# A change to a kernel

A Trainium2 kernel in raw Bass. Each change is traced through the code before it is run; then its result is given, and at the end why.

## The inputs

From the reference program:

~~~python
kernel_name = 'mk_seq_postln_d2_jaxref_r8_3eb1c5'
~~~

The reference program's inputs, by name, type and shape:

~~~text
L0_attn_x: float32 [16, 256, 128]
L0_attn_norm_scale: float32 [128]
L0_attn_wq: float32 [128, 16, 64]
L0_attn_wk: float32 [128, 16, 64]
L0_attn_wv: float32 [128, 16, 64]
L0_attn_w_out: float32 [16, 64, 128]
L0_attn_b_out: float32 [128]
L0_ffn_router_w: float32 [128, 8]
L0_ffn_router_b: float32 [8]
L0_ffn_sw1: float32 [128, 256]
L0_ffn_sb1: float32 [256]
L0_ffn_sw2: float32 [256, 128]
L0_ffn_sb2: float32 [128]
L0_ffn_rw1: float32 [8, 128, 256]
L0_ffn_rb1: float32 [8, 256]
L0_ffn_rw2: float32 [8, 256, 128]
L0_ffn_rb2: float32 [8, 128]
L1_attn_Wqkv: float32 [384, 128]
L1_attn_Wproj: float32 [128, 128]
L1_attn_bproj: float32 [128]
L1_ffn_router_w: float32 [8, 128]
L1_ffn_w1: float32 [8, 512, 128]
L1_ffn_w2: float32 [8, 128, 512]
~~~

## The kernel

This version passes the check below. Parts that the changes do not touch are left out, as marked.

~~~python
import concourse.bass as bass
from concourse import mybir
from contextlib import ExitStack
F32 = mybir.dt.float32
ALU = mybir.AluOpType
ACT = mybir.ActivationFunctionType
AX = mybir.AxisListType
P = 128
ROWS, S, D = 16, 256, 128
NT = S // P
H, DH = 16, 64
HP = H // 2
E = 8
HID0, HID1 = 256, 512
M0, M1 = HID0 // P, HID1 // P
NH1, DH1 = 16, 8
LN_EPS, RMS_EPS = 1e-5, 1e-6
FIRST, LAST = 2, ROWS - 2
FILL_B = {(0, 0): ["WT0"], (0, 1): ["D0p0", "D0p1"], (1, 0): ["D0p2"], (1, 1): ["D0p3", "D0base"],
          (2, 1): ["X2T"], (3, 0): ["LQ0", "LQ1"]}
FILL_C = {(2, 0): ["D1e0"], (2, 1): ["D1e1"], (3, 1): ["D1e2"], (4, 0): ["D1e3"], (5, 0): ["D1e4"],
          (6, 0): ["D1e5"]}
def fill_units(it, s, place):
    b, c = 1 <= it <= ROWS, 2 <= it <= ROWS + 1
    return (FILL_B.get((s, place), []) if b else []) + (FILL_C.get((s, place), []) if c else [])
def pe_units(it):
    a, b, c, nxt = it < ROWS, 1 <= it <= ROWS, 2 <= it <= ROWS + 1, it < ROWS - 1
    order = []
    rings = {"A": ["A0", "A1"], "F": ["F0", "F1"], "G": ["F0", "F1", "T0", "T1"]}
    turn = {k: 0 for k in rings}
    def put(ring, *names, on=True):
        for name in names if on else ():
            banks = rings.get(ring, [ring])
            order.append((name, banks[turn.get(ring, 0) % len(banks)]))
            if ring in turn:
                turn[ring] += 1
    put("A", "QK0", "V0", on=a)
    put("S0", "S0", on=a)
    put("S1", "S1", on=a)
    put("A", "QK1", "V1", "V2", "V3", on=a)
    for s in range(HP):
        put("S0", f"S{2 * s + 2}", on=a and s + 1 < HP)
        put("S1", f"S{2 * s + 3}", on=a and s + 1 < HP)
        put("A", f"O{s - 1}", on=a and s >= 1)
        put("F", *fill_units(it, s, 0))
        put("T0", f"T{2 * s}", on=a)
        put("T1", f"T{2 * s + 1}", on=a)
        put("A", f"QK{s + 2}", on=a and s + 2 < HP)
        put("F", *fill_units(it, s, 1))
    put("A", f"O{HP - 1}", on=a)
    put("F", "D1e6", on=c)
    put("A", "OUT", on=a)
    put("F", "D1e7", on=c)
    put("F", "AOT", "PROJ", on=b)
    put("A", "X1T", "R0", on=a)
    put("G", *[f"U0_{u}" for u in range(E + 1)], on=a)
    put("F", "X3T", "R1", on=b)
    put("G", *[f"U1_{u}" for u in range(2 * E - 4)], on=b)
    put("A", "HT", on=nxt)
    put("G", *[f"U1_{u}" for u in range(2 * E - 4, 2 * E)], on=b)
    return order
PRE = [("HT", "A0")]
BANKS = ["S0", "S1", "T0", "T1", "A0", "A1", "F0", "F1"]
def count_units(it):
    seen = {k: 0 for k in BANKS}
    for units in [PRE] + [pe_units(i) for i in range(it)]:
        for _, bank in units:
            seen[bank] += 1
    return seen
class Iteration:
    def __init__(self, it, step, banks):
        self.it, self.step, self.banks = it, step, banks
        self.a, self.b, self.c = it < ROWS, 1 <= it <= ROWS, 2 <= it <= ROWS + 1
        self.next = it < ROWS - 1
        seen, self.nth = count_units(it), {}
        self.per = {k: 0 for k in BANKS}
        for name, bank in pe_units(it):
            seen[bank] += 1
            self.per[bank] += 1
            self.nth[name] = (bank, seen[bank])
    def at(self, lag, per, k):
        return (self.it - lag) * per + k + self.step * per
    def fill(self, name, before=0):
        bank, n = self.nth[name]
        return self.banks[bank][1], n - before + self.step * self.per[bank]
    def drain(self, name, before=0):
        bank, n = self.nth[name]
        return self.banks[bank][2], n - before + self.step * self.per[bank]
    def bank(self, name):
        return self.banks[self.nth[name][0]][0]
class Before(Iteration):
    def __init__(self, banks):
        self.it, self.step, self.banks = -1, 0, banks
        self.a = self.b = self.c = False
        self.next = True
        self.nth, self.per = {"HT": ("A0", 1)}, {k: 0 for k in BANKS}
def transformer_blocks(nc, x_in, norm_scale, wq_in, wk_in, wv_in, wo_in, b_out_in,
# ... lines 98 to 100 left out
    with ctx:
        def sb(name, *shape):
            return ctx.enter_context(nc.sbuf_tensor(name, list(shape), F32))
        def sem(name):
            return ctx.enter_context(nc.semaphore(name))
        wq, wk, wv = (sb(n, P, H * DH) for n in ("wq", "wk", "wv"))
        wo = sb("wo", P, HP, D)
        nscale = sb("nscale", P, 1)
        b_out = sb("b_out", P, 1, D)
        bproj = sb("bproj", P, 1, D)
        router0 = sb("router0", P, E)
        router0_b = sb("router0_b", P, 1, E)
        router1 = sb("router1", P, E)
        up0 = sb("up0", P, E + 1, HID0)
        up0_b = sb("up0_b", P, E + 1, M0)
        down0 = sb("down0", P, E + 1, M0, D)
        down0_b = sb("down0_b", E + 1, D)
        wqkv1 = sb("wqkv1", P, 3 * D)
        wproj = sb("wproj", P, D)
        up1 = sb("up1", P, E, HID1)
        down1 = sb("down1", P, E, M1, D)
# ... lines 122 to 139 left out
        y1 = sb("y1", P, NT, D)
        x1 = sb("x1", P, NT, D)
        x1T = sb("x1T", P, S)
# ... lines 143 to 145 left out
        x2_plus = sb("x2_plus", P, NT, D)
# ... lines 147 to 156 left out
        aoT = sb("aoT", P, S)
        y3 = sb("y3", P, NT, D)
        x3 = sb("x3", P, NT, D)
        x3T = sb("x3T", P, S)
        hid1 = sb("hid1", P, E, M1, S)
        y4 = sb("y4", P, NT, D)
# ... lines 163 to 174 left out
        var_eps = [sb(f"var_eps{i}", P, NT) for i in range(4)]
        std_inv = [sb(f"std_inv{i}", P, NT) for i in range(4)]
        banks = {}
        for n in BANKS:
            t = ctx.enter_context(nc.psum_tensor(f"bank_{n}", [P, 512], F32))
            banks[n] = (t, sem(f"filled_{n}"), sem(f"drained_{n}"))
        w_loaded = sem("w_loaded")
        consts_ready = sem("consts_ready")
        wq_scaled = sem("wq_scaled")
        x_loaded = sem("x_loaded")
        sq_ready = sem("sq_ready")
        rms_ready = sem("rms_ready")
        h_ready = sem("h_ready")
        xplus_ready = sem("xplus_ready")
        probs_ready = sem("probs_ready")
        max_ready = sem("max_ready")
        stats_ready = [sem(f"stats_ready{i}") for i in range(4)]
        std_ready = [sem(f"std_ready{i}") for i in range(4)]
        ln_ready = [sem(f"ln_ready{i}") for i in range(4)]
        shifted_ready = [sem(f"shifted_ready{i}") for i in range(2)]
        rexp_ready = [sem(f"rexp_ready{i}") for i in range(2)]
        gates_ready = sem("gates_ready")
        x2plus_ready = sem("x2plus_ready")
        score_ready = sem("score_ready")
        exp1_ready = sem("exp1_ready")
        prod_ready = sem("prod_ready")
        pv1_ready = sem("pv1_ready")
        ao_ready = sem("ao_ready")
        stored = sem("stored")
        def run(eng, body, before=None):
            if before:
                before(Before(banks))
            for it in range(FIRST):
                body(Iteration(it, 0, banks))
            with eng.Fori(0, LAST - FIRST + 1) as step:
                body(Iteration(FIRST, step, banks))
            for it in range(LAST + 1, ROWS + 2):
                body(Iteration(it, 0, banks))
        def settled(eng, step):
            eng.drain()
        def head_pairs(t, hs):
            full = [P, hs.stop - hs.start, NH1, DH1]
            return (qkv1[:, t, hs, 0, :].rearrange("p h (a d) -> p h a d", a=1).broadcast_to(full),
                    qkv1[:, t, :, 1, :].rearrange("p (a g) d -> p a g d", a=1).broadcast_to(full))
        n_loads = [0]
        block = ctx.enter_context(nc.Block())
        @block.sync
        def _(sp):
            def load(dst, src):
                sp.dma_start(dst, src).then_inc(w_loaded, 16)
                n_loads[0] += 16
            def load_x(row):
                sp.dma_start(x_row[:], x_in[row, :, :].rearrange("(t p) d -> p t d", p=P)).then_inc(x_loaded, 16)
            def replicate(src, n):
                return bass.AP(src.tensor, src.offset, [[0, P], [1, n]])
            load_x(0)
            sp.dma_start(nscale[:], norm_scale.rearrange("(p a) -> p a", a=1)).then_inc(stored, 16)
            for dst, src in ((wv, wv_in), (wq, wq_in), (wk, wk_in)):
                load(dst[:], src.rearrange("d h e -> d (h e)"))
            load(wo[:], wo_in.rearrange("h e d -> (h e) d").rearrange("(s p) d -> p s d", p=P))
            load(b_out[:, 0, :], replicate(b_out_in, D))
            load(bproj[:, 0, :], replicate(bproj_in, D))
            load(router0_b[:, 0, :], replicate(router0_b_in, E))
            load(router0[:], router0_in)
            load(router1[:], router1_in)
            load(up0[:, 0:E, :], rw1_in.rearrange("e d h -> d e h"))
            load(up0[:, E, :], sw1_in)
            load(up0_b[:, 0:E, :], rb1_in)
            load(up0_b[:, E, :], sb1_in)
            load(down0[:, 0:E, :, :].rearrange("p e k d -> p (e k) d"), rw2_in.rearrange("e h d -> (e h) d").rearrange("(k p) d -> p k d", p=P))
            load(down0[:, E, :, :], sw2_in.rearrange("(k p) d -> p k d", p=P))
            load(down0_b[0:E, :], rb2_in)
            load(down0_b[E:E + 1, :], sb2_in.rearrange("(a d) -> a d", a=1))
            load(wqkv1[:], wqkv1_in)
            load(wproj[:], wproj_in)
            load(up1[:], w1_in)
            load(down1[:], w2_in)
            def body(v):
                if v.next:
                    sp.wait_ge(h_ready, v.at(0, 1, 1))
                    sp.wait_ge(xplus_ready, v.at(0, 1, 1))
                    load_x(v.it + 1 + v.step)
                if v.c:
                    sp.wait_ge(ln_ready[3], v.at(2, 1, 1))
                    sp.dma_start(out[v.it - 2 + v.step, :, :].rearrange("(t p) d -> p t d", p=P), x4[:]).then_inc(stored, 16)
            run(sp, body)
            sp.wait_ge(stored, 16 * (ROWS + 1))
        @block.gpsimd
        def _(pool):
            g = nc.gpsimd
            g.memset(ident[:], 0.0).then_inc(consts_ready, 1)
            pool.wait_ge(consts_ready, 1)
            g.affine_select(out=ident[:], in_=ident[:], compare_op=ALU.not_equal, fill=1.0, base=0,
                            pattern=[[-1, P]], channel_multiplier=1)
            g.memset(minus_half[:], -0.5)
            for i in range(2):
                g.memset(top2[i][:], -3.0e38)
                g.memset(gates[i][:, :, E:E + 1], 1.0)
            g.memset(ln_eps[:], LN_EPS)
            g.memset(rms_eps[:], RMS_EPS)
            g.memset(one_over_d[:], 1.0 / D).then_inc(consts_ready, 1)
            pool.wait_ge(consts_ready, 2)
            pool.wait_ge(w_loaded, n_loads[0])
            def inverse_std(v, i, lag):
                pool.wait_ge(stats_ready[i], v.at(lag, 1, 1))
                settled(pool, g.tensor_tensor(var_eps[i][:], mv[i][:, :, 1], ln_eps[:], ALU.add))
                g.tensor_tensor(std_inv[i][:], var_eps[i][:], minus_half[:], ALU.pow).then_inc(std_ready[i], 1)
            def rms(v):
                pool.wait_ge(sq_ready, v.at(-1, 1, 1))
                settled(pool, g.tensor_tensor(mean_sq[:], sum_sq[:], one_over_d[:], ALU.mult))
                settled(pool, g.tensor_tensor(mean_sq[:], mean_sq[:], rms_eps[:], ALU.add))
                g.tensor_tensor(rms_inv[:], mean_sq[:], minus_half[:], ALU.pow).then_inc(rms_ready, 1)
            def plus(v):
                pool.wait_ge(x_loaded, v.at(-1, 16, 16))
                if v.a:
                    pool.wait_ge(*v.drain("OUT"))
                g.tensor_tensor(x_plus[:], x_row[:], b_out[:, 0:1, :].broadcast_to([P, NT, D]), ALU.add).then_inc(xplus_ready, 1)
            def head_product(v):
                pool.wait_ge(*v.drain("LQ1"))
                for half in range(2):
                    hs = slice(half * 8, half * 8 + 8)
                    q, k = head_pairs(1, hs)
                    ins = g.tensor_tensor(prod[:, 1, hs], q, k, ALU.mult)
                ins.then_inc(prod_ready, 1)
            def value_product(v, t):
                pool.wait_ge(exp1_ready, v.at(1, NT, t + 1))
                for half in range(2):
                    hs = slice(half * 8, half * 8 + 8)
                    ins = g.tensor_tensor(
                        pv1[:, t, hs], exp1[:, t, hs].rearrange("p h (a g) -> p h a g", a=1).broadcast_to([P, 8, DH1, NH1]),
                        qkv1[:, t, :, 2, :].rearrange("p g (a d) -> p a d g", a=1).broadcast_to([P, 8, DH1, NH1]), ALU.mult)
                ins.then_inc(pv1_ready, 1)
            def body(v):
                if v.b:
                    inverse_std(v, 1, 1)
                    pool.wait_ge(ln_ready[1], v.at(1, 1, 1))
                    g.tensor_tensor(x2_plus[:], x2[:], bproj[:, 0:1, :].broadcast_to([P, NT, D]), ALU.add).then_inc(x2plus_ready, 1)
                    head_product(v)
                    value_product(v, 0)
                    value_product(v, 1)
                if v.a:
                    inverse_std(v, 0, 0)
                if v.c:
                    inverse_std(v, 3, 2)
                if v.b:
                    inverse_std(v, 2, 1)
                if v.next:
                    rms(v)
                    plus(v)
            def before(v):
                rms(v)
                plus(v)
            run(pool, body, before)
        @block.scalar
        def _(act):
            sc = nc.scalar
            act.wait_ge(w_loaded, n_loads[0])
            act.wait_ge(consts_ready, 2)
            sc.activation(wq[:], wq[:], ACT.Copy, scale=float(DH) ** -0.5).then_inc(wq_scaled, 1)
            def squares_of(v):
                act.wait_ge(x_loaded, v.at(-1, 16, 16))
                for t in range(NT):
                    ins = sc.activation(squares[:, t, :], x_row[:, t, :], ACT.Square, accum_out=sum_sq[:, t:t + 1])
                ins.then_inc(sq_ready, 1)
            def copy_out(v, name, dst, src):
                act.wait_ge(*v.fill(name))
                sc.activation(dst, src, ACT.Copy).then_inc(v.drain(name)[0], 1)
            def v_out(v, n):
                t, half = n // 2, n % 2
                copy_out(v, f"V{n}", values[:, t, half * 512:half * 512 + 512], v.bank(f"V{n}")[:, :])
            def o_out(v, s):
                copy_out(v, f"O{s}", oT[:, s, :], v.bank(f"O{s}")[:, 0:S])
            def qk_out(v, s):
                copy_out(v, f"QK{s}", qk[:, s % 2], v.bank(f"QK{s}")[:, :].rearrange("p (a n) -> p a n", a=2))
            def softmax_exp(v, h):
                act.wait_ge(max_ready, v.at(0, H, h + 1))
                for t in range(NT):
                    ins = sc.activation(probs[:, h // 2 % 2, h % 2, t, :], v.bank(f"S{h}")[:, t * S:(t + 1) * S], ACT.Exp,
                                        bias=neg_max[:, h, t:t + 1],
                                        accum_out=row_sum[:, h // 2 % 2, h % 2 * NT + t:h % 2 * NT + t + 1])
                ins.then_inc(v.drain(f"S{h}")[0], 1)
            def probsT_out(v, h):
                copy_out(v, f"T{h}", probsT[:, h % 2], v.bank(f"T{h}")[:, :].rearrange("p (k q) -> p k q", k=NT))
            def router_exp(v, i):
                lag = i + 1
                act.wait_ge(shifted_ready[i], v.at(lag, 1, 1))
                sc.activation(rexp[i][:], shifted[i][:], ACT.Exp).then_inc(rexp_ready[i], 1)
            def head_exp(v, t):
                act.wait_ge(score_ready, v.at(1, NT, t + 1))
                sc.activation(exp1[:, t], score1[:, t], ACT.Exp, scale=1.0 / 8.0).then_inc(exp1_ready, 1)
            def gelu0(v, u):
                act.wait_ge(*v.fill(f"U0_{u}"))
                for m in range(M0):
                    ins = sc.activation(hid0[:, u, m, :], v.bank(f"U0_{u}")[:, m * S:(m + 1) * S], ACT.Gelu,
                                        bias=up0_b[:, u, m:m + 1])
                ins.then_inc(v.drain(f"U0_{u}")[0], 1)
            def gelu1(v, u):
                act.wait_ge(*v.fill(f"U1_{u}"))
                e, m = u // 2, u % 2 * 2
                sc.activation(hid1[:, e, m:m + 2, :], v.bank(f"U1_{u}")[:, :].rearrange("p (m n) -> p m n", m=2),
                              ACT.Gelu).then_inc(v.drain(f"U1_{u}")[0], 1)
            def fill_out(v, s, place):
                for name in fill_units(v.it, s, place):
                    if name == "X2T":
                        copy_out(v, name, x2T[:], v.bank(name)[:, 0:S])
                    if name in ("LQ0", "LQ1"):
                        copy_out(v, name, qkv1[:, int(name[2])].rearrange("p h c d -> p (h c d)"), v.bank(name)[:, 0:3 * D])
            def body(v):
                if v.a:
                    qk_out(v, 0)
                if v.b:
                    router_exp(v, 0)
                if v.c:
                    router_exp(v, 1)
                if v.a:
                    v_out(v, 0)
                    qk_out(v, 1)
                    softmax_exp(v, 0)
                    softmax_exp(v, 1)
                    v_out(v, 2)
                for s in range(HP):
                    if v.a and s + 1 < HP:
                        softmax_exp(v, 2 * s + 2)
                        softmax_exp(v, 2 * s + 3)
                    if v.a and s >= 1:
                        o_out(v, s - 1)
                    fill_out(v, s, 0)
                    if v.a:
                        probsT_out(v, 2 * s)
                        probsT_out(v, 2 * s + 1)
                        if s + 2 < HP:
                            qk_out(v, s + 2)
                    fill_out(v, s, 1)
                    if v.b and s in (4, 5):
                        head_exp(v, s - 4)
                if v.a:
                    o_out(v, HP - 1)
                if v.b:
                    copy_out(v, "AOT", aoT[:], v.bank("AOT")[:, 0:S])
                if v.a:
                    for u in range(E + 1):
                        gelu0(v, u)
                if v.next:
                    squares_of(v)
                if v.b:
                    for u in range(2 * E):
                        gelu1(v, u)
            run(act, body, squares_of)
        @block.vector
        def _(dve):
            ve = nc.vector
            dve.wait_ge(w_loaded, n_loads[0])
            dve.wait_ge(stored, 16)
            dve.wait_ge(consts_ready, 2)
            def head_max(v, h):
                dve.wait_ge(*v.fill(f"S{h}"))
                ve.tensor_reduce(neg_max[:, h, :], v.bank(f"S{h}")[:, :].rearrange("p (t k) -> p t k", t=NT),
                                 AX.X, ALU.max, negate=True).then_inc(max_ready, 1)
            def normalise(v, s):
                for j in range(2):
                    dve.wait_ge(*v.drain(f"S{2 * s + j}"))
                settled(dve, ve.reciprocal(row_inv[:, s % 2, :], row_sum[:, s % 2, :]))
                for j in range(2):
                    for t in range(NT):
                        n = j * NT + t
                        ins = ve.tensor_scalar(probs[:, s % 2, j, t, :], probs[:, s % 2, j, t, :], row_inv[:, s % 2, n:n + 1],
                                               None, ALU.mult)
                    ins.then_inc(probs_ready, 1)
            def v_out(v, n):
                dve.wait_ge(*v.fill(f"V{n}"))
                ve.tensor_copy(values[:, n // 2, n % 2 * 512:n % 2 * 512 + 512], v.bank(f"V{n}")[:, :]).then_inc(v.drain(f"V{n}")[0], 1)
            def ln_stats(v, i, y, lag):
                for t in range(NT):
                    settled(dve, ve.bn_stats(stats[i][:, t, :], y[:, t, :]))
                for t in range(NT):
                    ins = ve.bn_aggr(mv[i][:, t, :], stats[i][:, t, :])
                ins.then_inc(stats_ready[i], 1)
            def ln_apply(v, i, y, dst, lag):
                dve.wait_ge(std_ready[i], v.at(lag, 1, 1))
                for t in range(NT):
                    ins = ve.tensor_scalar(dst[:, t, :], y[:, t, :], mv[i][:, t, 0:1], std_inv[i][:, t:t + 1],
                                           ALU.subtract, ALU.mult)
                ins.then_inc(ln_ready[i], 1)
            def route(v, i):
                for t in range(NT):
                    settled(dve, ve.max(top8[i][:, t, :], logits[i][:, t, :]))
                settled(dve, ve.tensor_copy(top2[i][:, :, 0:2], top8[i][:, :, 0:2]))
                for t in range(NT):
                    settled(dve, ve.match_replace(marked[i][:, t, :], top2[i][:, t, :], logits[i][:, t, :], -3.0e38))
                ve.tensor_tensor(shifted[i][:], logits[i][:], top8[i][:, :, 0:1].broadcast_to([P, NT, E]),
                                 ALU.subtract).then_inc(shifted_ready[i], 1)
                settled(dve, ve.tensor_tensor(marked[i][:], marked[i][:], logits[i][:], ALU.not_equal))
            def gate(v, i, lag):
                dve.wait_ge(rexp_ready[i], v.at(lag, 1, 1))
                settled(dve, ve.reduce_sum(rsum[i][:], rexp[i][:], AX.X))
                settled(dve, ve.reciprocal(rsum[i][:], rsum[i][:]))
                settled(dve, ve.tensor_tensor(marked[i][:], marked[i][:], rexp[i][:], ALU.mult))
                ins = ve.tensor_tensor(gates[i][:, :, 0:E], marked[i][:], rsum[i][:].rearrange("p (t a) -> p t a", a=1).broadcast_to([P, NT, E]),
                                       ALU.mult)
                if i == 0:
                    ins.then_inc(gates_ready, 1)
                settled(dve, ins)
            def mix(v, name, i, experts, acc, first):
                dve.wait_ge(*v.fill(name))
                y = v.bank(name)[:, 0:len(experts) * NT * D].rearrange("p (j t d) -> p j t d", j=len(experts), t=NT)
                for j, e in enumerate(experts):
                    src = first if e == 0 else acc
                    for t in range(NT):
                        ins = ve.scalar_tensor_tensor(acc[:, t, :], y[:, j, t, :], gates[i][:, t, e:e + 1], src[:, t, :],
                                                      ALU.mult, ALU.add)
                    if e == experts[-1]:
                        ins.then_inc(v.drain(name)[0], 1)
                    settled(dve, ins)
            def head_product(v):
                dve.wait_ge(*v.drain("LQ0"))
                q, k = head_pairs(0, slice(0, NH1))
                settled(dve, ve.tensor_tensor(prod[:, 0], q, k, ALU.mult))
            def head_scores(v, t):
                if t == 1:
                    dve.wait_ge(prod_ready, v.at(1, 1, 1))
                settled(dve, ve.reduce_sum(score1[:, t], prod[:, t], AX.X))
                settled(dve, ve.reduce_max(max1[:], score1[:, t], AX.X))
                ve.tensor_tensor(score1[:, t], score1[:, t], max1[:].rearrange("p (h a) -> p h a", a=1).broadcast_to([P, NH1, NH1]),
                                 ALU.subtract).then_inc(score_ready, 1)
            def head_mix(v, t):
                dve.wait_ge(exp1_ready, v.at(1, NT, t + 1))
                settled(dve, ve.reduce_sum(sum1[:], exp1[:, t], AX.X))
                settled(dve, ve.reciprocal(inv1[:], sum1[:]))
                dve.wait_ge(pv1_ready, v.at(1, NT, t + 1))
                settled(dve, ve.reduce_sum(ao[:, t], pv1[:, t], AX.X))
                ve.tensor_tensor(ao[:, t], ao[:, t], inv1[:].rearrange("p (h a) -> p h a", a=1).broadcast_to([P, NH1, DH1]),
                                 ALU.mult).then_inc(ao_ready, 1)
            def input_norm(v):
                dve.wait_ge(rms_ready, v.at(-1, 1, 1))
                dve.wait_ge(x_loaded, v.at(-1, 16, 16))
                for t in range(NT):
                    ins = ve.tensor_scalar(h_row[:, t, :], x_row[:, t, :], rms_inv[:, t:t + 1], None, ALU.mult)
                ins.then_inc(h_ready, 1)
                dve.wait_ge(*v.fill("HT"))
                ve.tensor_scalar(hT[:], v.bank("HT")[:, 0:S], nscale[:, 0:1], None, ALU.mult).then_inc(v.drain("HT")[0], 1)
            def residual(v, name, y, x):
                dve.wait_ge(*v.fill(name))
                ve.tensor_tensor(y[:], v.bank(name)[:, 0:NT * D].rearrange("p (t d) -> p t d", t=NT),
                                 x[:], ALU.add).then_inc(v.drain(name)[0], 1)
                dve.drain()
            def transposed_out(v, name, xT):
                dve.wait_ge(*v.fill(name))
                ve.tensor_copy(xT[:], v.bank(name)[:, 0:S]).then_inc(v.drain(name)[0], 1)
            def fill_out(v, s, place):
                for name in fill_units(v.it, s, place):
                    if name == "WT0":
                        dve.wait_ge(*v.fill("WT0"))
                        ve.tensor_copy(gates0T[:], v.bank("WT0")[0:E + 1, 0:S]).then_inc(v.drain("WT0")[0], 1)
                    if name[:3] == "D0p":
                        p = int(name[3:])
                        mix(v, name, 0, (2 * p, 2 * p + 1), y2, x1)
                    if name == "D0base":
                        residual(v, name, y2, y2)
                        ln_stats(v, 1, y2, 1)
                    if name[:3] == "D1e":
                        mix(v, name, 1, (int(name[3:]),), y4, x3)
            def body(v):
# ... lines 537 to 545 left out
                if v.c:
                    gate(v, 1, 2)
                for s in range(HP):
                    if v.a and s + 1 < HP:
                        head_max(v, 2 * s + 2)
                        head_max(v, 2 * s + 3)
                    if v.b and s == 2:
                        ln_apply(v, 1, y2, x2, 1)
                    fill_out(v, s, 0)
                    if v.b and s in (4, 5):
                        head_scores(v, s - 4)
                    if v.b and s in (6, 7):
                        head_mix(v, s - 6)
                    if v.a and s + 1 < HP:
                        normalise(v, s + 1)
                    fill_out(v, s, 1)
                    if v.b and s == 3:
                        head_product(v)
                if v.c:
                    mix(v, "D1e6", 1, (6,), y4, x3)
                if v.a:
                    dve.wait_ge(xplus_ready, v.at(0, 1, 1))
                    residual(v, "OUT", y1, x_plus)
                    ln_stats(v, 0, y1, 0)
                if v.c:
                    mix(v, "D1e7", 1, (7,), y4, x3)
                    ln_stats(v, 3, y4, 2)
                if v.a:
                    ln_apply(v, 0, y1, x1, 0)
                if v.b:
                    dve.wait_ge(x2plus_ready, v.at(1, 1, 1))
                    residual(v, "PROJ", y3, x2_plus)
                    ln_stats(v, 2, y3, 1)
                if v.a:
                    transposed_out(v, "X1T", x1T)
                    dve.wait_ge(*v.fill("R0"))
                    ve.tensor_tensor(logits[0][:], v.bank("R0")[:, 0:NT * E].rearrange("p (t e) -> p t e", t=NT),
                                     router0_b[:, 0:1, :].broadcast_to([P, NT, E]), ALU.add).then_inc(v.drain("R0")[0], 1)
                    dve.drain()
                if v.c:
                    dve.wait_ge(stored, v.at(2, 16, 16))
                    ln_apply(v, 3, y4, x4, 2)
                if v.b:
                    ln_apply(v, 2, y3, x3, 1)
                if v.a:
                    route(v, 0)
                if v.b:
                    transposed_out(v, "X3T", x3T)
                    dve.wait_ge(*v.fill("R1"))
                    ve.tensor_copy(logits[1][:], v.bank("R1")[:, 0:NT * E].rearrange("p (t e) -> p t e", t=NT)).then_inc(v.drain("R1")[0], 1)
                    dve.drain()
                    route(v, 1)
                if v.next:
                    input_norm(v)
            run(dve, body, input_norm)
        @block.tensor
        def _(pe):
            te = nc.tensor
            pe.wait_ge(consts_ready, 2)
            pe.wait_ge(w_loaded, n_loads[0])
            pe.wait_ge(wq_scaled, 1)
            def tokens(t):
                return slice(t * P, (t + 1) * P)
            def transpose_row(bank, src):
                for t in range(NT):
                    ins = te.transpose(bank[0:src.shape[2], tokens(t)], src[:, t, :], ident[:])
                return ins
            def wait_drained(v, name, source):
                if v.nth[source][0] != v.nth[name][0]:
                    pe.wait_ge(*v.drain(source))
            def unit(v, name):
                bank = v.bank(name)
                if name[0] == "V":
                    n = int(name[1:])
                    return te.matmul(bank[:, :], hT[:, tokens(n // 2)], wv[:, n % 2 * 512:n % 2 * 512 + 512], start=True, stop=True)
                if name[:2] == "QK":
                    s = int(name[2:])
                    if s == 0:
                        pe.wait_ge(*drained_ht(v))
                    te.matmul(bank[:, 0:S], wq[:, tokens(s)], hT[:], start=True, stop=True)
                    return te.matmul(bank[:, S:2 * S], wk[:, tokens(s)], hT[:], start=True, stop=True)
                if name[0] == "S":
                    h = int(name[1:])
                    s, r = h // 2, slice(h % 2 * DH, h % 2 * DH + DH)
                    wait_drained(v, name, f"QK{s}")
                    for t in range(NT):
                        ins = te.matmul(bank[:, t * S:(t + 1) * S], qk[r, s % 2, 0, tokens(t)], qk[r, s % 2, 1, :], start=True, stop=True)
                    return ins
                if name[0] == "T":
                    h = int(name[1:])
                    pe.wait_ge(probs_ready, v.at(0, H, h + 1))
                    for k in range(NT):
                        for t in range(NT):
                            ins = te.transpose(bank[:, k * S + t * P:k * S + (t + 1) * P], probs[:, h // 2 % 2, h % 2, t, tokens(k)], ident[:])
                    return ins
                if name == "OUT":
                    wait_drained(v, name, f"O{HP - 1}")
                    for t in range(NT):
                        for s in range(HP):
                            ins = te.matmul(bank[:, tokens(t)], oT[:, s, tokens(t)], wo[:, s, :], start=s == 0, stop=s == HP - 1)
                    return ins
                if name[0] == "O":
                    s = int(name[1:])
                    if s == 0:
                        for n in range(2, 4):
                            wait_drained(v, name, f"V{n}")
                    for j in range(2):
                        pe.wait_ge(*v.drain(f"T{2 * s + j}"))
                    for k in range(NT):
                        for j in range(2):
# ... lines 656 to 658 left out
                    return ins
                if name == "X1T":
                    pe.wait_ge(ln_ready[0], v.at(0, 1, 1))
                    return transpose_row(bank, x1)
                if name == "X2T":
                    pe.wait_ge(ln_ready[1], v.at(1, 1, 1))
                    return transpose_row(bank, x2)
                if name == "X3T":
                    pe.wait_ge(ln_ready[2], v.at(1, 1, 1))
                    return transpose_row(bank, x3)
                if name == "HT":
                    pe.wait_ge(h_ready, v.at(-1, 1, 1))
                    return transpose_row(bank, h_row)
                if name in ("R0", "R1"):
                    xT, w = ((x1T, router0), (x3T, router1))[int(name[1])]
                    wait_drained(v, name, "X1T" if name == "R0" else "X3T")
                    for t in range(NT):
                        ins = te.matmul(bank[:, t * E:(t + 1) * E], xT[:, tokens(t)], w[:], start=True, stop=True)
                    return ins
                if name == "WT0":
                    pe.wait_ge(gates_ready, v.at(1, 1, 1))
                    return transpose_row(bank, gates[0])
                if name[:3] == "U0_":
                    e = int(name[3:])
                    for m in range(M0):
                        ins = te.matmul(bank[:, m * S:(m + 1) * S], up0[:, e, tokens(m)], x1T[:], start=True, stop=True)
                    return ins
                if name[:3] == "U1_":
                    u = int(name[3:])
                    for m in range(2):
                        ins = te.matmul(bank[:, m * S:(m + 1) * S], up1[:, u // 2, tokens(u % 2 * 2 + m)], x3T[:], start=True, stop=True)
                    return ins
                if name == "D0base":
                    wait_drained(v, name, "WT0")
                    for t in range(NT):
                        for k in range(M0):
                            te.matmul(bank[:, tokens(t)], hid0[:, E, k, tokens(t)], down0[:, E, k, :], start=k == 0, stop=False)
                        ins = te.matmul(bank[:, tokens(t)], gates0T[:, tokens(t)], down0_b[:], start=False, stop=True)
                    return ins
                if name[:3] in ("D0p", "D1e"):
                    hid, down, m, n = ((hid0, down0, M0, 2), (hid1, down1, M1, 1))[int(name[1])]
                    for j in range(n):
                        e = n * int(name[3:]) + j
# ... lines 702 to 706 left out
                if name in ("LQ0", "LQ1"):
                    t = int(name[2])
                    wait_drained(v, name, "X2T")
                    return te.matmul(bank[:, 0:3 * D], x2T[:, tokens(t)], wqkv1[:], start=True, stop=True)
                if name == "AOT":
                    pe.wait_ge(ao_ready, v.at(1, NT, NT))
                    return transpose_row(bank, ao[:].rearrange("p t h d -> p t (h d)"))
                assert name == "PROJ"
                wait_drained(v, name, "AOT")
                for t in range(NT):
                    ins = te.matmul(bank[:, tokens(t)], aoT[:, tokens(t)], wproj[:], start=True, stop=True)
                return ins
            def drained_ht(v):
                if v.it == 0:
                    return banks["A0"][2], 1
                bank, n = Iteration(v.it - 1, v.step, banks).nth["HT"]
                return banks[bank][2], n + v.step * v.per[bank]
            def body(v):
                for name, bank in (pe_units(v.it) if v.it >= 0 else PRE):
                    free, count = v.drain(name, before=1)
                    if v.it > 0 or count:
                        pe.wait_ge(free, count)
                    unit(v, name).then_inc(v.fill(name)[0], 1)
            run(pe, body, body)
def kernel(**inputs):
# ... lines 732 to 750 left out
    args = [nc.dram_tensor(k, v.shape, mb.dt.from_np(v.dtype), kind="ExternalInput").ap() for k, v in arrays.items()]
    out = nc.dram_tensor("out", (16, 256, 128), mb.dt.from_np(np.dtype("float32")), kind="ExternalOutput").ap()
# ... lines 753 to 756 left out
~~~

## The check

Each version is built for the chip and then run in the instruction-level simulator with its race detector on. The run must end, and the outputs must be finite and agree with the reference within bounds. A version can fail by a data race, a semaphore race, a deadlock, NaN or inf, wrong values, a read of memory that it has not written, or a refusal by the build. The simulator fills memory that was never written with NaN and refuses most reads of bytes that still belong to an earlier tile.

## Change 1, to the kernel above

~~~diff
--- before.py
+++ after.py
@@ -16,10 +16,10 @@
 NH1, DH1 = 16, 8
 LN_EPS, RMS_EPS = 1e-5, 1e-6
 FIRST, LAST = 2, ROWS - 2
-FILL_B = {(0, 0): ["WT0"], (0, 1): ["D0p0", "D0p1"], (1, 0): ["D0p2"], (1, 1): ["D0p3", "D0base"],
-          (2, 1): ["X2T"], (3, 0): ["LQ0", "LQ1"]}
-FILL_C = {(2, 0): ["D1e0"], (2, 1): ["D1e1"], (3, 1): ["D1e2"], (4, 0): ["D1e3"], (5, 0): ["D1e4"],
-          (6, 0): ["D1e5"]}
+FILL_B = {(0, 0): ["WT0"], (0, 1): ["D0p0"], (1, 0): ["D0p1"], (1, 1): ["D0p2"],
+          (2, 0): ["D0p3", "D0base"], (3, 0): ["X2T"], (3, 1): ["LQ0", "LQ1"]}
+FILL_C = {(2, 1): ["D1e0"], (3, 0): ["D1e1"], (4, 0): ["D1e2"], (5, 0): ["D1e3"], (6, 0): ["D1e4"],
+          (7, 1): ["D1e5"]}
 def fill_units(it, s, place):
     b, c = 1 <= it <= ROWS, 2 <= it <= ROWS + 1
     return (FILL_B.get((s, place), []) if b else []) + (FILL_C.get((s, place), []) if c else [])
@@ -47,15 +47,20 @@
         put("T1", f"T{2 * s + 1}", on=a)
         put("A", f"QK{s + 2}", on=a and s + 2 < HP)
         put("F", *fill_units(it, s, 1))
-    put("A", f"O{HP - 1}", on=a)
-    put("F", "D1e6", on=c)
-    put("A", "OUT", on=a)
-    put("F", "D1e7", on=c)
-    put("F", "AOT", "PROJ", on=b)
-    put("A", "X1T", "R0", on=a)
-    put("G", *[f"U0_{u}" for u in range(E + 1)], on=a)
-    put("F", "X3T", "R1", on=b)
-    put("G", *[f"U1_{u}" for u in range(2 * E - 4)], on=b)
+    put("A", f"O{HP - 1}", "OUT", on=a)
+    put("F", "D1e6", "D1e7", on=c)
+    put("A", "X1T", on=a)
+    put("G", "U0_0", "U0_1", on=a)
+    put("A", "R0", on=a)
+    put("G", "U0_2", "U0_3", on=a)
+    put("G", "AOT", on=b)
+    put("G", "U0_4", on=a)
+    put("G", "PROJ", on=b)
+    put("G", "U0_5", "U0_6", "U0_7", on=a)
+    put("G", "X3T", on=b)
+    put("G", "U0_8", on=a)
+    put("G", "U1_0", "U1_1", "U1_2", "R1", on=b)
+    put("G", *[f"U1_{u}" for u in range(3, 2 * E - 4)], on=b)
     put("A", "HT", on=nxt)
     put("G", *[f"U1_{u}" for u in range(2 * E - 4, 2 * E)], on=b)
     return order
@@ -178,7 +183,7 @@
         for n in BANKS:
             t = ctx.enter_context(nc.psum_tensor(f"bank_{n}", [P, 512], F32))
             banks[n] = (t, sem(f"filled_{n}"), sem(f"drained_{n}"))
-        w_loaded = sem("w_loaded")
+        loaded = [sem(f"loaded{i}") for i in range(4)]
         consts_ready = sem("consts_ready")
         wq_scaled = sem("wq_scaled")
         x_loaded = sem("x_loaded")
@@ -216,39 +221,43 @@
             full = [P, hs.stop - hs.start, NH1, DH1]
             return (qkv1[:, t, hs, 0, :].rearrange("p h (a d) -> p h a d", a=1).broadcast_to(full),
                     qkv1[:, t, :, 1, :].rearrange("p (a g) d -> p a g d", a=1).broadcast_to(full))
-        n_loads = [0]
+        n_loads = [0] * 4
+        def wait_weights(eng, v, group):
+            first = {0: -1, 1: 0, 2: 1, 3: 1}[group]
+            if v.it == first:
+                eng.wait_ge(loaded[group], n_loads[group])
         block = ctx.enter_context(nc.Block())
         @block.sync
         def _(sp):
-            def load(dst, src):
-                sp.dma_start(dst, src).then_inc(w_loaded, 16)
-                n_loads[0] += 16
+            def load(group, dst, src):
+                sp.dma_start(dst, src).then_inc(loaded[group], 16)
+                n_loads[group] += 16
             def load_x(row):
                 sp.dma_start(x_row[:], x_in[row, :, :].rearrange("(t p) d -> p t d", p=P)).then_inc(x_loaded, 16)
             def replicate(src, n):
                 return bass.AP(src.tensor, src.offset, [[0, P], [1, n]])
             load_x(0)
             sp.dma_start(nscale[:], norm_scale.rearrange("(p a) -> p a", a=1)).then_inc(stored, 16)
-            for dst, src in ((wv, wv_in), (wq, wq_in), (wk, wk_in)):
-                load(dst[:], src.rearrange("d h e -> d (h e)"))
-            load(wo[:], wo_in.rearrange("h e d -> (h e) d").rearrange("(s p) d -> p s d", p=P))
-            load(b_out[:, 0, :], replicate(b_out_in, D))
-            load(bproj[:, 0, :], replicate(bproj_in, D))
-            load(router0_b[:, 0, :], replicate(router0_b_in, E))
-            load(router0[:], router0_in)
-            load(router1[:], router1_in)
-            load(up0[:, 0:E, :], rw1_in.rearrange("e d h -> d e h"))
-            load(up0[:, E, :], sw1_in)
-            load(up0_b[:, 0:E, :], rb1_in)
-            load(up0_b[:, E, :], sb1_in)
-            load(down0[:, 0:E, :, :].rearrange("p e k d -> p (e k) d"), rw2_in.rearrange("e h d -> (e h) d").rearrange("(k p) d -> p k d", p=P))
-            load(down0[:, E, :, :], sw2_in.rearrange("(k p) d -> p k d", p=P))
-            load(down0_b[0:E, :], rb2_in)
-            load(down0_b[E:E + 1, :], sb2_in.rearrange("(a d) -> a d", a=1))
-            load(wqkv1[:], wqkv1_in)
-            load(wproj[:], wproj_in)
-            load(up1[:], w1_in)
-            load(down1[:], w2_in)
+            for dst, src in ((wq, wq_in), (wk, wk_in), (wv, wv_in)):
+                load(0, dst[:], src.rearrange("d h e -> d (h e)"))
+            load(0, b_out[:, 0, :], replicate(b_out_in, D))
+            load(1, wo[:], wo_in.rearrange("h e d -> (h e) d").rearrange("(s p) d -> p s d", p=P))
+            load(1, router0_b[:, 0, :], replicate(router0_b_in, E))
+            load(1, router0[:], router0_in)
+            load(1, up0_b[:, 0:E, :], rb1_in)
+            load(1, up0_b[:, E, :], sb1_in)
+            load(1, up0[:, 0:E, :], rw1_in.rearrange("e d h -> d e h"))
+            load(1, up0[:, E, :], sw1_in)
+            load(2, down0[:, 0:E, :, :].rearrange("p e k d -> p (e k) d"), rw2_in.rearrange("e h d -> (e h) d").rearrange("(k p) d -> p k d", p=P))
+            load(2, down0[:, E, :, :], sw2_in.rearrange("(k p) d -> p k d", p=P))
+            load(2, down0_b[0:E, :], rb2_in)
+            load(2, down0_b[E:E + 1, :], sb2_in.rearrange("(a d) -> a d", a=1))
+            load(2, bproj[:, 0, :], replicate(bproj_in, D))
+            load(2, wqkv1[:], wqkv1_in)
+            load(2, wproj[:], wproj_in)
+            load(3, router1[:], router1_in)
+            load(3, up1[:], w1_in)
+            load(3, down1[:], w2_in)
             def body(v):
                 if v.next:
                     sp.wait_ge(h_ready, v.at(0, 1, 1))
@@ -274,7 +283,7 @@
             g.memset(rms_eps[:], RMS_EPS)
             g.memset(one_over_d[:], 1.0 / D).then_inc(consts_ready, 1)
             pool.wait_ge(consts_ready, 2)
-            pool.wait_ge(w_loaded, n_loads[0])
+            pool.wait_ge(loaded[0], n_loads[0])
             def inverse_std(v, i, lag):
                 pool.wait_ge(stats_ready[i], v.at(lag, 1, 1))
                 settled(pool, g.tensor_tensor(var_eps[i][:], mv[i][:, :, 1], ln_eps[:], ALU.add))
@@ -306,6 +315,7 @@
                 ins.then_inc(pv1_ready, 1)
             def body(v):
                 if v.b:
+                    wait_weights(pool, v, 2)
                     inverse_std(v, 1, 1)
                     pool.wait_ge(ln_ready[1], v.at(1, 1, 1))
                     g.tensor_tensor(x2_plus[:], x2[:], bproj[:, 0:1, :].broadcast_to([P, NT, D]), ALU.add).then_inc(x2plus_ready, 1)
@@ -328,8 +338,8 @@
         @block.scalar
         def _(act):
             sc = nc.scalar
-            act.wait_ge(w_loaded, n_loads[0])
             act.wait_ge(consts_ready, 2)
+            act.wait_ge(loaded[0], n_loads[0])
             sc.activation(wq[:], wq[:], ACT.Copy, scale=float(DH) ** -0.5).then_inc(wq_scaled, 1)
             def squares_of(v):
                 act.wait_ge(x_loaded, v.at(-1, 16, 16))
@@ -405,13 +415,12 @@
                         if s + 2 < HP:
                             qk_out(v, s + 2)
                     fill_out(v, s, 1)
-                    if v.b and s in (4, 5):
-                        head_exp(v, s - 4)
+                    if v.b and s in (5, 6):
+                        head_exp(v, s - 5)
                 if v.a:
                     o_out(v, HP - 1)
-                if v.b:
-                    copy_out(v, "AOT", aoT[:], v.bank("AOT")[:, 0:S])
-                if v.a:
+                if v.a:
+                    wait_weights(act, v, 1)
                     for u in range(E + 1):
                         gelu0(v, u)
                 if v.next:
@@ -423,7 +432,6 @@
         @block.vector
         def _(dve):
             ve = nc.vector
-            dve.wait_ge(w_loaded, n_loads[0])
             dve.wait_ge(stored, 16)
             dve.wait_ge(consts_ready, 2)
             def head_max(v, h):
@@ -549,35 +557,36 @@
                     if v.a and s + 1 < HP:
                         head_max(v, 2 * s + 2)
                         head_max(v, 2 * s + 3)
-                    if v.b and s == 2:
+                    if v.b and s == 3:
                         ln_apply(v, 1, y2, x2, 1)
                     fill_out(v, s, 0)
-                    if v.b and s in (4, 5):
-                        head_scores(v, s - 4)
-                    if v.b and s in (6, 7):
-                        head_mix(v, s - 6)
+                    if v.b and s == 4:
+                        head_product(v)
+                    if v.b and s in (5, 6):
+                        head_scores(v, s - 5)
                     if v.a and s + 1 < HP:
                         normalise(v, s + 1)
+                    if v.b and s == 7:
+                        head_mix(v, 0)
                     fill_out(v, s, 1)
-                    if v.b and s == 3:
-                        head_product(v)
-                if v.c:
-                    mix(v, "D1e6", 1, (6,), y4, x3)
                 if v.a:
                     dve.wait_ge(xplus_ready, v.at(0, 1, 1))
                     residual(v, "OUT", y1, x_plus)
                     ln_stats(v, 0, y1, 0)
                 if v.c:
+                    mix(v, "D1e6", 1, (6,), y4, x3)
+                if v.a:
+                    ln_apply(v, 0, y1, x1, 0)
+                if v.c:
                     mix(v, "D1e7", 1, (7,), y4, x3)
+                if v.a:
+                    transposed_out(v, "X1T", x1T)
+                if v.c:
                     ln_stats(v, 3, y4, 2)
-                if v.a:
-                    ln_apply(v, 0, y1, x1, 0)
                 if v.b:
-                    dve.wait_ge(x2plus_ready, v.at(1, 1, 1))
-                    residual(v, "PROJ", y3, x2_plus)
-                    ln_stats(v, 2, y3, 1)
-                if v.a:
-                    transposed_out(v, "X1T", x1T)
+                    head_mix(v, 1)
+                if v.a:
+                    wait_weights(dve, v, 1)
                     dve.wait_ge(*v.fill("R0"))
                     ve.tensor_tensor(logits[0][:], v.bank("R0")[:, 0:NT * E].rearrange("p (t e) -> p t e", t=NT),
                                      router0_b[:, 0:1, :].broadcast_to([P, NT, E]), ALU.add).then_inc(v.drain("R0")[0], 1)
@@ -586,10 +595,14 @@
                     dve.wait_ge(stored, v.at(2, 16, 16))
                     ln_apply(v, 3, y4, x4, 2)
                 if v.b:
-                    ln_apply(v, 2, y3, x3, 1)
+                    transposed_out(v, "AOT", aoT)
+                    dve.wait_ge(x2plus_ready, v.at(1, 1, 1))
+                    residual(v, "PROJ", y3, x2_plus)
+                    ln_stats(v, 2, y3, 1)
                 if v.a:
                     route(v, 0)
                 if v.b:
+                    ln_apply(v, 2, y3, x3, 1)
                     transposed_out(v, "X3T", x3T)
                     dve.wait_ge(*v.fill("R1"))
                     ve.tensor_copy(logits[1][:], v.bank("R1")[:, 0:NT * E].rearrange("p (t e) -> p t e", t=NT)).then_inc(v.drain("R1")[0], 1)
@@ -602,8 +615,6 @@
         def _(pe):
             te = nc.tensor
             pe.wait_ge(consts_ready, 2)
-            pe.wait_ge(w_loaded, n_loads[0])
-            pe.wait_ge(wq_scaled, 1)
             def tokens(t):
                 return slice(t * P, (t + 1) * P)
             def transpose_row(bank, src):
@@ -622,6 +633,9 @@
                     s = int(name[2:])
                     if s == 0:
                         pe.wait_ge(*drained_ht(v))
+                        if v.it == 0:
+                            pe.wait_ge(loaded[0], n_loads[0])
+                            pe.wait_ge(wq_scaled, 1)
                     te.matmul(bank[:, 0:S], wq[:, tokens(s)], hT[:], start=True, stop=True)
                     return te.matmul(bank[:, S:2 * S], wk[:, tokens(s)], hT[:], start=True, stop=True)
                 if name[0] == "S":
@@ -639,9 +653,16 @@
                             ins = te.transpose(bank[:, k * S + t * P:k * S + (t + 1) * P], probs[:, h // 2 % 2, h % 2, t, tokens(k)], ident[:])
                     return ins
                 if name == "OUT":
-                    wait_drained(v, name, f"O{HP - 1}")
+                    wait_weights(pe, v, 1)
+                if name == "D0p0":
+                    wait_weights(pe, v, 2)
+                if name == "X3T":
+                    wait_weights(pe, v, 3)
+                if name == "OUT":
                     for t in range(NT):
                         for s in range(HP):
+                            if t == 0 and s == HP - 1:
+                                wait_drained(v, name, f"O{s}")
                             ins = te.matmul(bank[:, tokens(t)], oT[:, s, tokens(t)], wo[:, s, :], start=s == 0, stop=s == HP - 1)
                     return ins
                 if name[0] == "O":
~~~

### Trace

1. Diff, in order.
   - `FILL_B`, `FILL_C`: experts, X2T, LQ and D1e units move to later slots (banks F0/F1).
   - `pe_units` tail: OUT directly follows O7. U0 units move ahead of R0. AOT, PROJ, X3T and R1 join ring G (F0, F1, T0, T1), with U1_0 to U1_2 ahead of R1.
   - `w_loaded` becomes four semaphores `loaded[0..3]`, with `n_loads` per group and a helper `wait_weights`. The loads are regrouped and reordered.
   - Pool: waits for group 0 at the start, group 2 in the first b trip.
   - ACT: waits for group 0 and later group 1. `head_exp` moves to s = 5, 6, and the AOT copy is removed.
   - DVE: the global weight wait is removed. `ln_apply` 1, `head_product`, `head_scores` and `head_mix` move. The tail is reordered, and AOT is copied by DVE.
   - PE: the global waits go, replaced by waits in QK0, OUT, D0p0 and X3T. The OUT wait on O7 moves inside the s loop.

2. Weights, group 0: wq, wk, wv, b_out, four DMAs, count 64. Does anything read before its group lands? The `sp` block is traced first, so `n_loads` is complete when the other bodies read it. PE QK0 of trip 0 waits 64 and `wq_scaled`, and V0 follows it. HT in `PRE` needs only `ident` and `h_row`. Pool waits group 0 before `plus` reads `b_out`. Each wait asks for the group's full total, so partial counts of several DMAs cannot satisfy it.

3. Groups 1 to 3. `wo` is read by OUT after `wait_weights(pe, v, 1)` at it 0; `up0` and `router0` come after OUT. ACT waits group 1 before `up0_b`, and DVE before `router0_b`. Group 2 is awaited at D0p0 in it 1, ahead of `down0`, `down0_b`, `wqkv1` and `wproj`; Pool waits it before `bproj`. Group 3 is awaited at X3T in it 1, ahead of `up1` and `router1`; `down1` is read from it 2. `nscale` is covered by `stored` >= 16. These close.

4. OUT: does s = 0..6 of `oT` have an order before the moved wait? Ring A's end is O5, O6, O7, OUT, because QK stops at s = 5. With O6 on bank Y, O7 is on X and OUT on Y. OUT's bank wait `v.drain(name, before=1)` is exactly O6's drain; O7's bank wait is O5's. Earlier copies lie before these on ACT's strict FIFO. Slice s = 7 is guarded by `wait_drained(v, name, f"O{s}")` at t = 0, before its first read, and t = 1 follows. Closed.

5. Fill slots. DVE runs `ln_apply(v, 1, ...)` at s = 3 before `fill_out(3,0)`. D0base at (2,0) has issued its statistics. X2T at (3,0) and LQ0, LQ1 at (3,1) precede `head_product` at s = 4, which waits LQ0's drain. Scores at s = 5, 6 match ACT's `head_exp` at 5, 6. `head_mix(0)` at s = 7 and `head_mix(1)` after D1e7 precede the AOT wait. No reversed order shows.

6. Ring G in a middle trip: U0_0 F0, U0_1 F1, U0_2 T0, U0_3 T1, AOT F0, U0_4 F1, PROJ T0, U0_5 T1, U0_6 F0, U0_7 F1, X3T T0, U0_8 T1, U1_0 F0, U1_1 F1, U1_2 T0, R1 T1. Could this deadlock? AOT needs `ao_ready`, raised by DVE before it waits R0's fill; PE's wait for AOT does not depend on anything later in PE. PROJ waits AOT's drain, which DVE does after R0, already issued by PE. X3T needs `ln_ready[2]`, which follows PROJ and `route`. ACT only needs the U0 fills in order. No cycle.

7. Who orders `x1T` before U0_0? The sole writer is DVE: `ve.tensor_copy(xT[:], v.bank(name)[:, 0:S])`, which increments X1T's drain. The reader is `te.matmul(..., up0[:, e, tokens(m)], x1T[:], ...)`, and the U0 branch has no wait of its own. In the old order R0 came between X1T and U0_0, and R0 calls `wait_drained(v, name, "X1T")`; PE's in-order queue passed that to U0. Now the order is X1T (A ring), U0_0 (F0), U0_1 (F1), R0.

8. Does the bank wait close it? In it 0 no unit has used F0: `count` is 0 and `v.it` is 0, so `if v.it > 0 or count` skips the wait. U0_0 issues right behind the X1T transposes, while DVE's copy still waits for X1T's fill. PE therefore reads `x1T` unordered with its write. U0_1 on F1 is the same. For it >= 2 F0's and F1's last users are D1e units; DVE drains D1e7 before it copies X1T, so those drains say nothing about X1T either. The access is a true read/write race in every a trip. In trip 0 the bytes were also never written.

9. The same question for `x3T`: U1_0 on F0 waits only for U0_6's drain, and U1_1 on F1 for U0_7's, both by ACT. X3T is on T0, so its drain is first required by U1_2. U0_8 on T1 waits U0_5. U1_0 and U1_1 thus read `x3T` unordered with DVE's copy. R1 does wait, but comes after them.

10. Remaining places. `aoT` is now written by DVE after AOT's fill, and PROJ calls `wait_drained` on AOT (F0 against T0), so it is ordered. `prod` and `pv1` keep their semaphores. The partly omitted parts of `body` and `unit` do not include the U0 and U1 branches, which are printed whole.

11. Weighing: the missing X1T order is certain on every schedule and met first, in trip 0; the X3T one follows in trip 1. With the race detector on, the expected report is a data race between the DVE write and the PE read of `x1T`. An unwritten or NaN read in trip 0 is the other face of the same fault and could be reported ahead of it.

Verdict before the run: it fails with a data race (chance of passing: 3 in 100).

### Result

The version read memory that it had not written, or went out of bounds.

~~~text
RuntimeError: Attempt to read data for sbuf tensor x1T (id: 47) accessed memory that's uninitialized
~~~

## Trying a fix

Steps 7 to 9 found this fault. The message's `x1T` (id 47) is the operand that U0_0 reads in trip 0 before DVE's X1T copy, hence uninitialized rather than reported as a race. U1_0 and U1_1 need the same cure for `x3T`.

~~~diff
--- before.py
+++ after.py
@@ -702,4 +702,6 @@
                 if name[:3] == "U0_":
                     e = int(name[3:])
+                    if e == 0:
+                        wait_drained(v, name, "X1T")
                     for m in range(M0):
                         ins = te.matmul(bank[:, m * S:(m + 1) * S], up0[:, e, tokens(m)], x1T[:], start=True, stop=True)
@@ -707,4 +709,6 @@
                 if name[:3] == "U1_":
                     u = int(name[3:])
+                    if u == 0:
+                        wait_drained(v, name, "X3T")
                     for m in range(2):
                         ins = te.matmul(bank[:, m * S:(m + 1) * S], up1[:, u // 2, tokens(u % 2 * 2 + m)], x3T[:], start=True, stop=True)
~~~

U0_0 and U1_0 now wait for the copies of `x1T` and `x3T`, and PE's queue order covers the later units. Neither wait can close a cycle: DVE reaches X1T before it waits for R0, and X3T before R1, and neither copy needs a later PE unit. Bank counts do not change. The remaining risk is another fault of the large reordering that trip 0 hid, possibly beside the left-out lines. Chance of passing: 89 in 100.

The patched version passed the check.

The pass confirms both waits together; neither hunk ran alone, and the patched version was not run on a chip. The patch cures the fault and adds only the order that the reads need: U0_0 and U1_0 can no longer overlap the copies. The reordering of change 1 stays. In middle trips, R0 and R1 repeat a wait that an earlier unit on PE has already made.

## Why change 1 failed

In the passing kernel R0 preceded every U0 unit and R1 every U1 unit, so PE's order carried their waits to the matmuls that have none. A read of what another engine writes is covered only if the reading engine has waited, ahead of the read, for an increment that comes after that write.

The rule of initialised bytes comes from the check and its message; the missing order comes from the code. The Trainium skill's overview page says that engines run independently and synchronise only through semaphores, so a chip could be harmed as well: stale or leftover `x1T` could enter the expert matmuls (not run).

The trace in hindsight. Steps 7 and 8 reached the real cause. The failing step is 11, and with it the verdict: "the expected report is a data race", with the unwritten read set aside as "the other face of the same fault". It allowed that the unwritten read could be reported first, but ranked the race report ahead of it without checking. Step 8 already held the deciding facts: trip 0, no bank wait, and the sole writer still waiting for a fill that PE raises just before `U0_0`. The stated check fails a read of memory not yet written, so the first read in trip 0 meets that rule at once, whereas a race needs the later write to be paired with it.

Step 9 is right that `x3T` is unordered in U1_0 and U1_1, but it does not mention that in trip 1 those bytes too may be unwritten. Its banks are those of a trip with U0 units; in trip 16, which has none, X3T is on T0, U1_0 on T1, U1_1 on F0 and U1_2 on F1, so U1_2 was unordered there as well. The patched version orders this second place through the `u == 0` wait; the failing run stopped before reaching it. The bank assignments in steps 4 and 6 recount correctly.

To carry over. When units are reordered on an in-order engine, check whether a unit moved ahead relied on a wait inside the one it passed. If an unordered read by a matmul falls in the first trip and runs ahead of the first write of those bytes, forecast an unwritten read ahead of a race.
